# A change to a kernel

A Trainium2 kernel in raw Bass. Each change is traced through the code before it is run; then its result is given, and at the end why.

## The inputs

From the reference program:

~~~python
kernel_name = 'mk_decoder_preln_d1_seqx_r4_4fdc66'
~~~

The reference program's inputs, by name, type and shape:

~~~text
x: float32 [16, 256, 256]
ctx_1024: float32 [16, 77, 256]
L0_attn_W: float32 [256, 768]
L0_xattn_Wq: float32 [256, 256]
L0_xattn_bq: float32 [256]
L0_xattn_Wk: float32 [256, 256]
L0_xattn_bk: float32 [256]
L0_xattn_Wv: float32 [256, 256]
L0_xattn_bv: float32 [256]
L0_ffn_Wfc_s: float32 [256, 1024]
L0_ffn_bfc_s: float32 [1024]
L0_ffn_Wproj_s: float32 [1024, 256]
L0_ffn_bproj_s: float32 [256]
L0_ffn_Wr: float32 [256, 8]
L0_ffn_Wfc: float32 [8, 256, 1024]
L0_ffn_bfc: float32 [8, 1024]
L0_ffn_Wproj: float32 [8, 1024, 256]
L0_ffn_bproj: float32 [8, 256]
~~~

## The kernel

This version passes the check below. Parts that the changes do not touch are left out, as marked.

~~~python
from contextlib import ExitStack
import concourse.bass as bass
from concourse import mybir
F32 = mybir.dt.float32
F16 = mybir.dt.float16
I32 = mybir.dt.int32
U32 = mybir.dt.uint32
ALU = mybir.AluOpType
ACT = mybir.ActivationFunctionType
AX = mybir.AxisListType
ds = bass.ds
P = 128
LN_EPS = 1e-5
ATTN_EPS = 1e-6
W_SCALE = 256.0
# ... lines 16 to 21 stand in the diff
    B, S, D = x.shape
    CK = ctx_in.shape[1]
    E, _, H = fc.shape
    T = B * S
    TB = S // P
    TILES = T // P
    DK = D // P
    FC = H // P
# ... lines 30 to 33 left out
    ROW = D + E + 1
    HALVES = 2 * (E + 1)
    SCALE = float(D) ** -0.5 / (A_SCALE * A_SCALE)
# ... lines 37 to 48 left out
    with ExitStack() as stack:
        def sb(name, shape, dt):
            return stack.enter_context(nc.sbuf_tensor(name, shape, dt))
# ... lines 52 to 56 left out
        w2 = sb("w2_parts", [P, HALVES * 2048], F16)
        rows = sb("rows", [P, TILES, ROW], F32)
        rows16 = rows[:, :, :].bitcast(F16)
        rows_i = rows[:, :, :].bitcast(I32)
        stage1 = sb("stage_w1", [P, 1024], F32)
        stage2 = sb("stage_w2", [P, 4, 256], F32)
        ident = sb("ident", [P, P], F32)
        earlier = sb("earlier", [P, P], F16)
        ones16 = sb("ones16", [P, P], F16)
        NB1 = (E + 1) * FC
        bias_cols = sb("bias_columns", [P, NB1 + 2 * DK], F32)
        bq = bias_cols[:, NB1:NB1 + DK]
        bk = bias_cols[:, NB1 + DK:NB1 + 2 * DK]
        stats = sb("stats", [P, 3, TB, 6], F32)
        mv = sb("mean_var", [P, 3, TB, 2], F32)
        var_eps = sb("var_eps", [P, 3 * TB], F32)
# ... lines 73 to 89 stand in the diff
        FW = MW * TB + 512 + 1024 + 512 + 1024 + 1024 + 256
        fbuf = sb("expert_buffers", [P, FW], F32)
        at = [0]
        def cut(n):
            at[0] += n
            return fbuf[:, at[0] - n:at[0]]
        x2blk = cut(512).rearrange("p (t n) -> p t n", t=TB)
        xT = [cut(512).bitcast(F16).rearrange("p (l k n) -> p l k n", k=DK, l=2) for _ in range(2)]
        g32 = [cut(256) for _ in range(2)]
        gs = [cut(256).bitcast(F16).rearrange("p (l n) -> p l n", l=2) for _ in range(4)]
# ... lines 100 to 102 left out
        gate = [sb(f"gate{i}", [P, TB], F32) for i in range(2)]
        token = [sb(f"token{i}", [P, TB], I32) for i in range(SLOTS)]
        def words(w, first, halves):
            return w[:, first * 2048:(first + halves) * 2048].bitcast(F32)
        store = w2[:, 8 * 2048:16 * 2048].rearrange("p (b t l k n) -> p b t l k n", b=B, t=TB, l=2, k=DK)
        regions = [[words(w1, 12, 4), 0, 4096], [words(w1, 4, 4), 0, 4096], [words(w2, 4, 4), 0, 4096],
                   [words(w2, 0, 4), 0, 4096], [words(w1, 0, 4), 0, 4096]]
        def lend(n, pattern=None, **dims):
            for r in regions:
                if r[2] - r[1] >= n:
                    r[1] += n
                    ap = r[0][:, r[1] - n:r[1]]
# ... lines 115 to 122 stand in the diff
        halves16 = [h.bitcast(F16).rearrange("p (t l n) -> p t l n", t=TB, l=2) for h in halves32]
        xnT = [lend(DK * S).bitcast(F16).rearrange("p (t l k n) -> p t l k n", t=TB, l=2, k=DK) for _ in range(2)]
        expk = lend(TB * D, "p (t n) -> p t n", t=TB)
        expq = lend(DK * S, "p (k n) -> p k n", k=DK)
        kfeat = lend(TB * D, "p (t n) -> p t n", t=TB)
        qfeatT = lend(DK * S, "p (k n) -> p k n", k=DK)
# ... lines 129 to 135 stand in the diff
        fold_cols = lend(2 * DK + 1)
        v2 = lend(D)
        bv = lend(D)
        prob = lend(TB * CK, "p (t n) -> p t n", t=TB)
        probT = lend(S)
        wr = lend(DK * E, "p (k n) -> p k n", k=DK)
        wr16 = lend(DK * E).bitcast(F16).rearrange("p (k l n) -> p k l n", k=DK, l=2)
        pad_row = lend(ROW)
        bias_rows = lend(P)
        wq = xn[1]
        wkT, wqT = halves32[1].rearrange("p (k n) -> p k n", k=DK), xn[2]
        key_bias = fold_cols[:, 0:DK]
        row_cols = fold_cols[:, DK:2 * DK]
        row_bias = fold_cols[:, 2 * DK:2 * DK + 1]
# ... lines 150 to 152 left out
        def scratch(n):
            route[0][1] += n
            return scratch_words[:, route[0][1] - n:route[0][1]]
        TE = TILES * E
        def te(ap):
            return ap.rearrange("p (t e) -> p t e", e=E)
# ... lines 159 to 166 stand in the diff
        g1 = scratch(TILES)
        g2 = scratch(TILES)
        totals = scratch(TE).rearrange("p (e t) -> p e t", e=E)
        keep = scratch(TE).rearrange("p (e t) -> p e t", e=E)
        upto = scratch(TE).rearrange("p (e t) -> p e t", e=E)
        base = scratch(TE).rearrange("p (e t) -> p e t", e=E)
        place = te(scratch(TE))
        chosen = te(scratch(TE))
        dest_f = scratch(2 * TILES).rearrange("p (j t) -> p j t", j=2)
        nblk_i = scratch(E).bitcast(I32)
        nblk_i2 = scratch(E).bitcast(I32)
        nblk = scratch(E)
        ones_e = scratch(E)
        blk_end = scratch(E)
        first_row = scratch(E)
        past = scratch(NRT * E).rearrange("p (n e) -> p n e", e=E)
        iota_blk = scratch(NRT)
        iota_blk_i = scratch(NRT).bitcast(I32)
        blk_f = scratch(NRT)
        bank0 = pb("bank0", [P, 512])
        bank_kv = pb("bank_kv", [P, 2, 512])
        bank3 = pb("bank3", [P, 512])
        bank_st = pb("bank_st", [P, 2, 512])
# ... lines 190 to 203 stand in the diff
        biasT_ps = bank0[:, 0:NB1 + 2 * DK]
        count_ps = bank6[:, :].rearrange("p (j n) -> p j n", j=2)
        hid = [bank_st[:, c, :] for c in range(2)]
        ysum = [bank_kv[:, c, :].rearrange("p (t n) -> p t n", t=TB) for c in range(2)]
        s = {}
        for name in ("proj_loaded0 proj_loaded1 proj_hi proj_lo const_loaded x_loaded ctx_loaded w1_loaded w2_loaded "
# ... lines 210 to 221 stand in the diff
                     "y_stored0 y_stored1 y_added").split():
            s[name] = sem(name)
        block = stack.enter_context(nc.Block())
        def live(b):
            return not isinstance(b, int) or 0 <= b < B
        def got(eng, name, b):
            eng.wait_ge(s[name], b + 1)
        def got_if(eng, name, b):
            if isinstance(b, int):
                b = min(b, B - 1)
                if b < 0:
                    return
            eng.wait_ge(s[name], b + 1)
        def apart(eng):
            eng.wait_ge(s["ones_set"], 1)
# ... lines 237 to 261 left out
        def _(sp):
            def load(dst, src):
                sp.dma_start(dst, src).then_inc(s["const_loaded"], 16)
            sp.dma_start(rows[:, 0:TB, 0:D], tiles_of(x_rows, 0)).then_inc(s["x_loaded"], 16)
# ... lines 266 to 279 left out
            def load_half(half, before):
# ... lines 281 to 283 left out
                sp.wait_ge(s["w1_lo"], before)
                sp.dma_start(stage1[:, :], a).then_inc(s["w1_loaded"], 16)
                sp.wait_ge(s["w2_lo"], before)
# ... lines 287 to 292 left out
            def step(i):
# ... lines 294 to 310 left out
                if (isinstance(b, int) and 1 <= b < B) or not isinstance(b, int):
                    sp.wait_ge(s["x_loaded"], b * 16)
                    sp.dma_start(rows[:, ds(b * TB, TB), 0:D], tiles_of(x_rows, b)).then_inc(s["x_loaded"], 16)
# ... lines 314 to 319 left out
                if live(i - 1):
                    b = i - 1
                    sp.wait_ge(s["ctxT_done"], b)
                    sp.dma_start(ctx_sb[0:CK, :], ctx_in[ds(b, 1)].rearrange("b s d -> s (b d)"))\
                        .then_inc(s["ctx_loaded"], 16)
# ... lines 325 to 333 left out
            sp.wait_ge(s["logits_done"], B)
            sp.wait_ge(s["pads_stored"], PAD_STEPS * 16)
            def load_b2(G, e):
                sp.wait_ge(s["y_read"], G)
                src = bproj_s.rearrange("(a n) -> a n", a=1) if isinstance(e, int) else bproj[ds(e, 1)]
                sp.dma_start(b2blk, src.broadcast_to([P, D])).then_inc(s["b2_loaded"], 16)
# ... lines 340 to 342 left out
            def shared_block(G, parity):
                if isinstance(G, int) and G == 0:
                    sp.wait_ge(s["x2_stored"], B * 16)
# ... lines 346 to 355 left out
            sp.wait_ge(s["rows_sent"], 2 * TILES * 16)
# ... lines 357 to 359 left out
            def load_xT(n, parity):
                if not (isinstance(n, int) and n < 2):
                    sp.wait_ge(s["up_done"], FC * (n + (NSH - 1)))
                sp.dma_start_transpose(xT[parity].rearrange("p l k n -> p (l k) n"),
                                       rows16_dram[ds(n, 1)].rearrange("a r w -> (a r) w")).then_inc(s[f"xT_loaded{parity}"], 16)
# ... lines 365 to 381 left out
                        load_rows(2 * j + 4)
            load_xT(NRT - 1, (NRT - 1) % 2)
            load_b2(NRT - 2 + NSH, expert_of(NRT - 2))
# ... lines 385 to 390 stand in the diff
            pool.memset(earlier[:, :], 1.0).then_inc(s["pow_set"], 1)
            pool.wait_ge(s["pow_set"], 2)
            pool.affine_select(out=ident[:, :], in_=ident[:, :], compare_op=ALU.not_equal, fill=1.0,
                               base=0, pattern=[[-1, P]], channel_multiplier=1).then_inc(s["ident_set"], 1)
            pool.memset(pad_row.bitcast(I32)[:, ROW - 1:ROW], T).then_inc(s["pow_set"], 1)
            pool.wait_ge(s["pow_set"], 3)
            pool.affine_select(out=earlier[:, :], in_=earlier[:, :], compare_op=ALU.is_gt, fill=0.0,
                               base=0, pattern=[[1, P]], channel_multiplier=-1).then_inc(s["ident_set"], 1)
            def convert_lo(half, before):
                pool.wait_ge(s["w1_hi"], before + 1)
                pool.tensor_tensor(w1[:, ds(half * 2048 + 1024, 1024)], stage1[:, :], w1[:, ds(half * 2048, 1024)],
                                   ALU.subtract).then_inc(s["w1_lo"], 1)
            def step(i):
                if (half := half_of(i)) is not None:
                    convert_lo(half, half - 2 * E)
                if not isinstance(i, int) or i < B + LAG - 1:
                    pool.wait_ge(s["var_ready"], i + 3)
                    pool.tensor_tensor(rstd[:, :], var_eps[:, :], minus_half[:, :], ALU.pow)\
                        .then_inc(s["rstd_ready"], 1)
# ... lines 410 to 424 stand in the diff
                for j in range(2):
                    pool.indirect_dma_start(
                        out=rows_dram, out_offset=bass.IndirectOffsetOnAxis(ap=dest[:, j, t:t + 1].bitcast(U32), axis=0),
                        in_=rows[:, t, :], in_offset=None).then_inc(s["rows_sent"], 16)
            last_token = pool.to_reg(T - 1)
            def add_block(n, slot):
# ... lines 431 to 437 left out
                pool.tensor_tensor(carrier[:, :], minus_half[:, 0:1], minus_half[:, 0:1], ALU.add)\
                    .then_inc(s["carried"], 1)
                for t in range(TB):
                    pool.indirect_dma_start(
                        out=out_rows, out_offset=bass.IndirectOffsetOnAxis(ap=token[slot][:, t:t + 1].bitcast(U32), axis=0),
                        in_=ybuf[slot % 2][:, t, :], in_offset=None, bounds_check=last_token, oob_is_err=False,
                        compute_op=ALU.add).then_inc(s["y_added"], 16)
# ... lines 445 to 452 left out
        def _(act):
            def copy(dst, src, name):
                act.activation(dst, src, ACT.Copy).then_inc(s[name], 1)
            def convert_w1(half, before):
                act.wait_ge(s["w1_loaded"], (before + 1) * 16)
                act.activation(w1[:, ds(half * 2048, 1024)], stage1[:, :], ACT.Copy, scale=W_SCALE)
                act.activation(stage1[:, :], stage1[:, :], ACT.Copy, scale=W_SCALE).then_inc(s["w1_hi"], 1)
            def convert_w2(half, before):
                act.wait_ge(s["w2_loaded"], (before + 1) * 16)
                act.activation(w2[:, ds(half * 2048, 1024)], flat_stage[1], ACT.Copy, scale=W_SCALE)\
                    .then_inc(s["w2_hi"], 1)
            def high(n, b):
                got(act, f"xn{n + 1}_ready", b)
# ... lines 466 to 477 stand in the diff
                if live(i - 3):
                    b = i - 3
                    got(act, "smax_ready", b)
                    got_if(act, "pT_done", b - 1)
                    for t in range(TB):
                        op = act.activation(prob[:, t, :], sc_ps[:, t, :], ACT.Exp, bias=nbias[:, t:t + 1],
                                            scale=SCALE, accum_out=psum_p[:, t:t + 1])
                    op.then_inc(s["p_ready"], 1)
                if live(i - 4):
                    b = i - 4
                    got(act, "xn3_ready", b)
                    act.wait_ge(s["x2_stored"], (b + 1) * 16)
                    act.activation(rows16[:, ds(b * TB, TB), 0:D], xn[2], ACT.Copy, scale=A_SCALE)\
# ... lines 491 to 493 left out
                if live(i):
                    got(act, "kv_done", i)
                    got_if(act, "kfeat_ready", i - 1)
                    act.activation(expk, bank_kv[:, :, 0:D], ACT.Exp, scale=UNSCALE).then_inc(s["expk_ready"], 1)
                    got_if(act, "state_done", i - 1)
                    act.activation(kfeat, bank_kv[:, :, 0:D], ACT.Relu, scale=UNSCALE).then_inc(s["reluk_ready"], 1)
                    act.activation(vones[:, :, 0:D], bank_kv[:, :, D:2 * D], ACT.Copy, scale=UNSCALE)\
                        .then_inc(s["v_copied"], 1)
                if live(i - 3):
                    got(act, "pT_done", i - 3)
# ... lines 504 to 509 stand in the diff
                    got_if(act, "qfeat_ready", i - 1)
# ... lines 511 to 519 stand in the diff
                    act.wait_ge(s["wkT_done"], 1)
                    copy(wkT, wT_ps[0], "wkT_copied")
                    act.wait_ge(s["wqT_done"], 1)
                    copy(wqT, wT_ps[1], "wqT_copied")
# ... lines 524 to 533 stand in the diff
                        act.activation(key16[:, m, 0, :], k2T_ps[:, m, :], ACT.Identity, bias=key_bias[:, m:m + 1])
                    act.activation(row16[0:1, 0, :], row_ps[0:1, :], ACT.Identity, bias=row_bias[0:1, :])\
                        .then_inc(s["key_hi"], 1)
            high(0, 0)
            for k in range(DK):
                act.wait_ge(s[f"proj_loaded{k}"], 16)
                act.activation(proj16[:, k, 0, :], flat_stage[k][:, 0:3 * D], ACT.Copy, scale=W_SCALE)\
                    .then_inc(s["proj_hi"], 1)
            for i in range(-2, B + LAG + 1):
                step(i)
            act.wait_ge(s["route_step"], 1)
            act.activation(edlog, dlog, ACT.Exp).then_inc(s["exp_gate"], 1)
            def convert_last(half, w, stage, loaded, done):
                act.wait_ge(s[loaded], (HALVES - 2 * E + half + 1) * 16)
                act.activation(w[:, half * 2048:half * 2048 + 1024], stage, ACT.Copy, scale=W_SCALE).then_inc(s[done], 1)
            def body(G, parity, routed, before, at_start=False, slot=0, prior=None, nth=None):
                e = E
                if routed:
                    e = act.value_load(blk_expert[0:1, ds(G - NSH, 1)], min_val=0, max_val=E - 1)
                for f in range(FC):
                    got(act, "up_done", FC * G + f)
                    if not (isinstance(G, int) and FC * G + f < 2):
                        act.wait_ge(s["g_ready"], FC * G + (f - 1))
                    bias = bias_cols[:, ds(e * FC + f, 1)]
                    act.activation(g32[f % 2], hid[f % 2][:, 0:BLK], ACT.Gelu_apprx_tanh, bias=bias,
                                   scale=UNSCALE).then_inc(s["gelu_done"], 1)
                    if isinstance(G, int) and G < NSH:
                        if f == 2:
                            convert_last(G, w1, stage1[:, :], "w1_loaded", "w1_hi")
                        elif f == 4:
                            convert_last(G, w2, flat_stage[1], "w2_loaded", "w2_hi")
            act.wait_ge(s["logits_done"], B)
            stream(act, body)
# ... lines 567 to 572 stand in the diff
                    apart(dve)
                dve.wait_ge(s[name], count)
            def layer_norm(n, b):
                got_if(dve, f"hi{n + 1}_ready", b - 1)
                if n == 1 and isinstance(b, int) and b == 0:
                    dve.wait_ge(s["cols_done"], 1)
                for t in range(TB):
                    r = rows[:, ds(b * TB + t, 1), 0:D].rearrange("p a n -> p (a n)")
                    op = dve.tensor_scalar(xn[n][:, t, :], r, mv[:, n, t, 0:1],
                                           rstd[:, n * TB + t:n * TB + t + 1], ALU.subtract, ALU.mult)
                op.then_inc(s[f"xn{n + 1}_ready"], 1)
            def low(n, b):
                got(dve, f"hi{n + 1}_ready", b)
                dve.scalar_tensor_tensor(halves16[n][:, :, 1, :], xn[n], A_SCALE, halves16[n][:, :, 0, :],
                                         ALU.mult, ALU.subtract).then_inc(s[f"lo{n + 1}_ready"], 1)
            def split_w2(half, before):
# ... lines 589 to 601 stand in the diff
                    low(0, 0)
                    for k in range(DK):
                        dve.wait_ge(s["proj_hi"], k + 1)
                        op = dve.scalar_tensor_tensor(proj16[:, k, 1, :], flat_stage[k][:, 0:3 * D], W_SCALE,
                                                      proj16[:, k, 0, :], ALU.mult, ALU.subtract)
                    op.then_inc(s["proj_lo"], 1)
                if live(i - 3):
                    b = i - 3
                    got(dve, "scores_done", b)
                    got_if(dve, "p_ready", b - 1)
                    chain(dve.reduce_max(nmax[:, :], sc_ps, AX.X, negate=True), "smax_step", b + 1)
                    dve.tensor_scalar(nbias[:, :], nmax[:, :], SCALE, None, ALU.mult).then_inc(s["smax_ready"], 1)
                if live(i - 2):
                    low(1, i - 2)
                if live(i - 4):
                    b = i - 4
                    got(dve, "hi3_ready", b)
# ... lines 619 to 636 stand in the diff
                    got(dve, "reluk_ready", i)
                    dve.scalar_tensor_tensor(kfeat, expk, 1.0, kfeat, ALU.min, ALU.add).then_inc(s["kfeat_ready"], 1)
                if live(i + 1) and not (isinstance(i, int) and i == -1):
                    low(0, i + 1)
                if live(i - 3):
                    got(dve, "p_ready", i - 3)
                    dve.reciprocal(rinv[:, :], psum_p[:, :]).then_inc(s["rinv_ready"], 1)
                if live(i - 1):
                    b = i - 1
                    got(dve, "attn_done", b)
                    chain(dve.tensor_scalar(zden[:, :], bank_st[:, :, D], ATTN_EPS, None, ALU.add),
                          "z_step", 2 * b + 1)
                    chain(dve.reciprocal(zinv[:, :], zden[:, :]), "z_step", 2 * b + 2)
                    for t in range(TB):
                        r = rows[:, ds(b * TB + t, 1), 0:D].rearrange("p a n -> p (a n)")
                        op = dve.scalar_tensor_tensor(r, bank_st[:, t, 0:D], zinv[:, t:t + 1], r, ALU.mult, ALU.add)
                    op.then_inc(s["x1_ready"], 1)
                if live(i):
                    got(dve, "reluq_ready", i)
                    dve.scalar_tensor_tensor(qfeatT, expq, 1.0, qfeatT, ALU.min, ALU.add).then_inc(s["qfeat_ready"], 1)
# ... lines 657 to 665 left out
                if norms:
                    for n, b in norms:
# ... lines 668 to 670 left out
                        else:
                            got(dve, "x1_ready" if n == 1 else "x2_ready", b)
                        for t in range(TB):
                            r = rows[:, ds(b * TB + t, 1), 0:D].rearrange("p a n -> p (a n)")
                            op = dve.bn_stats(stats[:, n, t, :], r)
                    chain(op, "sums_step", i + 3, own=True)
                    for n, b in norms:
                        for t in range(TB):
                            op = dve.bn_aggr(mv[:, n, t, :], stats[:, n, t, :])
                    chain(op, "stats_step", i + 3)
                    dve.tensor_scalar(var_eps[:, :].rearrange("p (n t) -> p n t", n=3), mv[:, :, :, 1], LN_EPS, None,
                                      ALU.add).then_inc(s["var_ready"], 1)
                if live(i - 2):
                    b = i - 2
                    got(dve, "key_hi", b)
                    for m in range(DK):
                        dve.scalar_tensor_tensor(key16[:, m, 1, :], k2T_ps[:, m, :], key_bias[:, m:m + 1],
# ... lines 688 to 695 stand in the diff
            dve.memset(mv[:, :, :, :], 1.0)
            dve.memset(vones[:, :, D:D + 1], 1.0)
            dve.memset(sixteen, A_SCALE).then_inc(s["sixteen_set"], 1)
            dve.memset(ones16[:, :], 1.0).then_inc(s["ones_set"], 1)
            dve.wait_ge(s["ones_set"], 1)
            for i in range(-2, B + LAG + 1):
                step(i)
            def then(op):
                route_count[0] += 1
# ... lines 705 to 718 stand in the diff
                if part == 0:
                    dve.wait_ge(s["exp_gate"], 1)
                    then(dve.tensor_scalar(gden, edlog, 1.0, None, ALU.add))
                    then(dve.reciprocal(g1, gden))
                elif part == 1:
                    then(dve.tensor_tensor(g2, g1, edlog, ALU.mult))
                    dve.tensor_tensor(gated, hot[0], over_e(g1), ALU.mult)
                elif part == 2:
                    then(dve.tensor_tensor(chosen, hot[1], over_e(g2), ALU.mult))
                    then(dve.tensor_tensor(rows[:, :, D:D + E], gated, chosen, ALU.add))
                elif part == 3:
                    dve.wait_ge(s["counts_done"], 1)
                    then(dve.tensor_copy(totals, count_ps[:, 1, :].rearrange("p (t e) -> p e t", e=E)))
                elif part == 4:
                    then(dve.tensor_tensor_scan(upto.rearrange("p e t -> p (e t)"), keep.rearrange("p e t -> p (e t)"),
# ... lines 734 to 764 left out
            def evacuate(G, parity, shared, prior=None):
# ... lines 766 to 780 left out
                if shared:
                    dve.wait_ge(s["x2blk_loaded"], 16 * (G + 1))
                    dve.tensor_tensor(ybuf[parity], ybuf[parity], x2blk, ALU.add).then_inc(s["y_ready"], 1)
# ... lines 784 to 827 left out
        def _(pe):
            def tile(t):
                return slice(t * P, (t + 1) * P)
            PASSES = ((0, 0), (0, 1), (1, 0))
# ... lines 832 to 836 left out
            def fold_weights():
                pe.wait_ge(s["wkT_copied"], 1)
                pe.wait_ge(s["wqT_copied"], 1)
# ... lines 840 to 842 left out
                op.then_inc(s["fold_done"], 1)
# ... lines 844 to 852 left out
                op.then_inc(s["cols_done"], 1)
            def step(i):
# ... lines 855 to 864 left out
                if live(i - 3):
                    b = i - 3
                    pe.wait_ge(s["turned2"], 16 * (b + 1))
                    got(pe, "key_ready", b)
                    got(pe, "v2_ready", b)
                    if isinstance(b, int) and b == 0:
                        pe.wait_ge(s["sixteen_set"], 1)
                    for t in range(TB):
                        for l in range(2):
                            pe.matmul(sc_ps[:, t, :], sixteen[0:1, :], row16[0:1, l, :], start=l == 0, stop=False)
                        for k in range(DK):
                            for a, c in PASSES:
# ... lines 877 to 882 stand in the diff
                    pe.wait_ge(s["turned1"], 16 * (i + 1))
                    for t in range(TB):
                        for k in range(DK):
                            for a, c in PASSES:
                                op = pe.matmul(bank_kv[:, t, :], xnT[0][:, t, a, k, :], proj16[:, k, c, D:3 * D],
                                               start=(k, a, c) == (0, 0, 0), stop=(k, a, c) == (DK - 1, 1, 0))
                    op.then_inc(s["kv_done"], 1)
                    got_if(pe, "reluq_ready", i - 1)
                    for m in range(DK):
                        for k in range(DK):
                            for a, c in PASSES:
# ... lines 894 to 896 left out
                    op.then_inc(s["q_done"], 1)
                if isinstance(i, int) and i == 0:
                    pe.wait_ge(s["const_loaded"], 9 * 16)
                    n = NB1 + 2 * DK
                    pe.transpose(biasT_ps, bias_rows[0:n, :], ident[0:n, 0:n]).then_inc(s["biasT_done"], 1)
                    transpose_weight(wT_ps[0], wk).then_inc(s["wkT_done"], 1)
                    transpose_weight(wT_ps[1], wq).then_inc(s["wqT_done"], 1)
                if live(i - 3):
                    got(pe, "p_ready", i - 3)
                    for t in range(TB):
                        op = pe.transpose(pT_ps[0:CK, tile(t)], prob[:, t, :], ident[:, :])
                    op.then_inc(s["pT_done"], 1)
                if live(i - 1):
                    b = i - 1
                    got(pe, "state_copied", b)
                    got(pe, "qfeat_ready", b)
                    for t in range(TB):
                        for m in range(DK):
# ... lines 915 to 929 stand in the diff
                    if isinstance(b, int) and b == 0:
                        pe.wait_ge(s["bias_ready"], 1)
                    got_if(pe, "x2_ready", b - 1)
                    for t in range(TB):
                        op = pe.matmul(pv_ps[:, t, :], probT[0:CK, tile(t)], v2[0:CK, :], start=True, stop=True)
# ... lines 935 to 961 stand in the diff
                    op.then_inc(s["logits_done"], 1)
            pe.wait_ge(s["ident_set"], 1)
            for i in range(-2, B + LAG + 1):
                step(i)
            def up(G, parity, e, f):
# ... lines 967 to 969 left out
                for k in range(DK):
                    w_hi, w_lo = (w1[:, ds(e * 4096 + (k * 2048 + part * 1024 + f * P), P)] for part in range(2))
# ... lines 972 to 995 left out
            def body(G, parity, routed, before, at_start=False, slot=0, prior=None, nth=None):
                def expert_of(n):
                    return pe.value_load(blk_expert[0:1, ds(n, 1)], min_val=0, max_val=E - 1)
                if isinstance(G, int) and G == NSH:
                    pe.wait_ge(s["routed"], 1)
                    pe.wait_ge(s["w1_lo"], HALVES)
# ... lines 1002 to 1007 left out
                for f in range(FC):
                    if f == 0 and routed:
                        pe.wait_ge(s[f"xT_loaded{parity}"], 16 * nth)
                    if f == 2 and isinstance(G, int) and G == NSH:
                        pe.wait_ge(s["w2_lo"], HALVES)
                    up(G, parity, e, f)
                    if f >= 2:
                        down(G, parity, e, f - 2)
# ... lines 1016 to 1022 stand in the diff
                        pe.matmul(count_ps[:, 0, :], earlier[:, :], picked, start=True, stop=True)
                        pe.matmul(count_ps[:, 1, :], ones16[:, :], picked, start=True, stop=True)\
                            .then_inc(s["counts_done"], 1)
                if is_last(G):
                    for f in range(FC - 2, FC):
                        down(G, parity, e, f)
            pe.wait_ge(s["x1_ready"], B)
            pe.wait_ge(s["w1_lo"], 2)
            pe.wait_ge(s["w2_lo"], 2)
# ... lines 1032 to 1049 left out
~~~

## The check

Each version is built for the chip and then run in the instruction-level simulator with its race detector on. The run must end, and the outputs must be finite and agree with the reference within bounds. A version can fail by a data race, a semaphore race, a deadlock, NaN or inf, wrong values, a read of memory that it has not written, or a refusal by the build. The simulator fills memory that was never written with NaN and refuses most reads of bytes that still belong to an earlier tile.

## Change 1, to the kernel above

~~~diff
--- before.py
+++ after.py
@@ -16,6 +16,7 @@
 A_SCALE = 16.0
 UNSCALE = 1.0 / (W_SCALE * A_SCALE)
 LAG = 4
+TOP_STEPS = {19: range(0, 15), 20: range(15, 16)}
 SLOTS = 4
 def decoder_layer(nc, x, ctx_in, attn_w, wq_in, bq_in, wk_in, bk_in, wv_in, bv_in,
                   fc_s, bfc_s, proj_s, bproj_s, wr_in, fc, bfc, proj, bproj, out):
@@ -73,17 +74,14 @@
         minus_half = sb("minus_half", [P, 3 * TB], F32)
         carrier = sb("wait_carrier", [P, 1], F32)
         rstd = sb("rstd", [P, 3 * TB], F32)
+        shift = sb("shift", [P, TB], F32)
         nmax = sb("nmax", [P, TB], F32)
         nbias = sb("nbias", [P, TB], F32)
         psum_p = sb("p_sum", [P, TB], F32)
         rinv = sb("rinv", [P, TB], F32)
         zden = sb("z_den", [P, TB], F32)
         zinv = sb("z_inv", [P, TB], F32)
-        lg = sb("logits", [P, TB, E], F32)
-        max8 = sb("max8", [P, TB, 8], F32)
-        max8_at = sb("max8_at", [P, TB, 8], U32)
-        top = sb("top_values", [P, TILES, 2], F32)
-        top_f = sb("top_experts", [P, TILES, 2], F32)
+        top = sb("top_values", [P, 2, TILES], F32)
         dest = sb("dest_rows", [P, 2, TILES], I32)
         blk_expert = sb("block_expert", [P, NRT], I32)
         MW = ROW - D
@@ -115,8 +113,11 @@
                     return ap.rearrange(pattern, **dims) if pattern else ap
             raise ValueError("no room")
         proj16 = lend(DK * 3 * D).bitcast(F16).rearrange("p (k l n) -> p k l n", k=DK, l=2)
-        fold = lend(DK * D, "p (k n) -> p k n", k=DK)
-        wk = lend(DK * D, "p (k n) -> p k n", k=DK)
+        fold16 = lend(DK * D).bitcast(F16).rearrange("p (k l n) -> p k l n", k=DK, l=2)
+        wk32 = lend(DK * D)
+        wk = wk32.rearrange("p (k n) -> p k n", k=DK)
+        wv16 = wk32.bitcast(F16).rearrange("p (k l n) -> p k l n", k=DK, l=2)
+        row16_cols = lend(DK).bitcast(F16).rearrange("p (k l) -> p k l", k=DK)
         wv = lend(DK * D, "p (k n) -> p k n", k=DK)
         xn = [lend(TB * D, "p (t n) -> p t n", t=TB) for _ in range(3)]
         halves32 = [lend(TB * D) for _ in range(2)]
@@ -129,7 +130,7 @@
         vones = lend(TB * (D + 1), "p (t n) -> p t n", t=TB)
         state = lend(DK * (D + 1), "p (k n) -> p k n", k=DK)
         ctx_sb = lend(D)
-        ctxT = lend(DK * CK, "p (k n) -> p k n", k=DK)
+        ctxT16 = lend(DK * CK).bitcast(F16).rearrange("p (k l n) -> p k l n", k=DK, l=2)
         key16 = lend(DK * CK).bitcast(F16).rearrange("p (k l n) -> p k l n", k=DK, l=2)
         row16 = lend(CK).bitcast(F16).rearrange("p (l n) -> p l n", l=2)
         sixteen = lend(P // 2).bitcast(F16)
@@ -159,8 +160,10 @@
         hot = [te(scratch(TE)) for _ in range(2)]
         gated = te(scratch(TE))
         picked = scratch(TE).bitcast(F16)[:, 0:TE]
-        iota_te = te(scratch(TE))
-        iota_i = scratch(TE).bitcast(I32)
+        logits = te(scratch(TE))
+        place_at = scratch(TILES)
+        below_i = scratch(E).bitcast(I32)
+        below_e = scratch(E)
         dlog = scratch(TILES)
         edlog = scratch(TILES)
         gden = scratch(TILES)
@@ -190,14 +193,14 @@
         bank6 = pb("bank6", [P, 512])
         bank7 = pb("bank7", [P, 512])
         qps = bank3[:, :].rearrange("p (k n) -> p k n", k=DK)
-        ctxT_ps = bank7[:, 0:DK * CK].rearrange("p (k n) -> p k n", k=DK)
+        ctxT_ps = bank6[:, 256:256 + DK * CK].rearrange("p (k n) -> p k n", k=DK)
         k2T_ps = bank7[:, 256:256 + DK * CK].rearrange("p (k n) -> p k n", k=DK)
         row_ps = bank7[:, 256 + DK * CK:256 + DK * CK + CK]
         v2_ps = bank7[:, 0:D]
         sc_ps = bank7[:, 0:TB * CK].rearrange("p (t n) -> p t n", t=TB)
         pT_ps = bank7[:, 0:S]
         pv_ps = bank0[:, :].rearrange("p (t n) -> p t n", t=TB)
-        lg_ps = bank6[:, 0:TB * E].rearrange("p (t n) -> p t n", t=TB)
+        lg_ps = bank6[:, 0:TILES * E].rearrange("p (t n) -> p t n", t=TILES)
         wT_ps = [bank7[:, :].rearrange("p (k n) -> p k n", k=DK), bank6[:, :].rearrange("p (k n) -> p k n", k=DK)]
         fold_ps = bank7[:, :].rearrange("p (k n) -> p k n", k=DK)
         cols_ps = bank6[:, 0:2 * DK + 1]
@@ -210,12 +213,12 @@
                      "x2_stored pads_stored ones_set ident_set pow_set biasT_done bias_ready sixteen_set wr_hi wr_ready "
                      "sums_step stats_step var_ready rstd_ready xn1_ready xn2_ready xn3_ready "
                      "hi1_ready hi2_ready hi3_ready lo1_ready lo2_ready lo3_ready turned1 turned2 turned3 "
-                     "kv_done q_done expk_ready v_copied expq_ready reluk_ready reluq_ready kfeat_ready qfeat_ready "
+                     "shift_ready kv_done q_done expk_ready v_copied expq_ready reluk_ready reluq_ready kfeat_ready qfeat_ready "
                      "state_done state_copied attn_done z_step x1_ready "
-                     "wkT_done wqT_done wkT_copied wqT_copied fold_done cols_done fold_ready "
-                     "ctxT_done ctxT_copied k2v2_done key_hi key_ready v2_ready "
+                     "wkT_done wqT_done wkT_copied wqT_copied fold_done cols_done fold_hi wv_hi cols_hi fold_ready "
+                     "ctxT_done ctxT_hi ctxT_lo k2v2_done key_hi key_ready v2_ready "
                      "scores_done smax_step smax_ready p_ready rinv_ready pT_done pT_copied pv_done x2_ready "
-                     "logits_done logits_copied max_step top_step top_ready w1_hi w2_hi w1_lo w2_lo "
+                     "logits_done top_step below_set w1_hi w2_hi w1_lo w2_lo "
                      "route_step route_iota exp_gate counts_done picked_ready routed rows_sent "
                      "up_done gelu_done g_hi g_ready down_done y_read y_ready "
                      "meta_taken carried meta_loaded xT_loaded0 xT_loaded1 x2blk_loaded b2_loaded "
@@ -385,6 +388,7 @@
             load_b2(NRT - 1 + NSH, expert_of(NRT - 1))
         @block.gpsimd
         def _(pool):
+            pool.iota(below_i, [[1, E]], base=-E, channel_multiplier=0).then_inc(s["below_set"], 1)
             pool.memset(minus_half[:, :], -0.5)
             pool.memset(pad_row, 0.0).then_inc(s["pow_set"], 1)
             pool.memset(ident[:, :], 0.0).then_inc(s["pow_set"], 1)
@@ -410,15 +414,14 @@
             steps(pool, step, LAG, B)
             pool.wait_ge(s["logits_done"], B)
             pool.wait_ge(s["lo3_ready"], B)
-            pool.iota(iota_i, [[0, TILES], [1, E]], base=0, channel_multiplier=0).then_inc(s["route_iota"], 1)
             pool.iota(iota_blk_i, [[1, NRT]], base=0, channel_multiplier=0).then_inc(s["route_iota"], 1)
             pool.memset(keep, 1.0).then_inc(s["route_iota"], 1)
             pool.memset(ones_e, 1.0)
-            pool.wait_ge(s["route_iota"], 3)
+            pool.wait_ge(s["route_iota"], 2)
             pool.memset(keep[:, :, 0:1], 0.0).then_inc(s["route_iota"], 1)
             pool.iota(rows_i[:, :, ROW - 1], [[P, TILES]], base=0, channel_multiplier=1)\
                 .then_inc(s["route_iota"], 1)
-            pool.wait_ge(s["route_iota"], 5)
+            pool.wait_ge(s["route_iota"], 4)
             pool.wait_ge(s["routed"], 1)
             pool.wait_ge(s["pads_stored"], PAD_STEPS * 16)
             for t in range(TILES):
@@ -466,12 +469,22 @@
                 if not (isinstance(b, int) and b == 0):
                     act.wait_ge(s[f"turned{n + 1}"], 16 * b)
                 act.activation(halves16[n][:, :, 0, :], xn[n], ACT.Copy, scale=A_SCALE).then_inc(s[f"hi{n + 1}_ready"], 1)
+            def norm_first(b):
+                act.wait_ge(s["shift_ready"], b)
+                got(act, "lo1_ready", b - 1)
+                for t in range(TB):
+                    op = act.activation(xn[0][:, t, :], rows[:, b * TB + t, 0:D], ACT.Identity,
+                                        bias=shift[:, t:t + 1], scale=rstd[:, t:t + 1])
+                op.then_inc(s["xn1_ready"], 1)
             def step(i):
                 if live(i - 1):
                     got(act, "state_done", i - 1)
                     copy(state, bank_st[:, :, 0:D + 1], "state_copied")
                 if live(i - 2):
                     high(1, i - 2)
+                if live(i - 2):
+                    got(act, "ctxT_done", i - 2)
+                    copy(ctxT16[:, :, 0, :], ctxT_ps, "ctxT_hi")
                 half = half_of(i)
                 if half is not None:
                     convert_w1(half, half - 2 * E)
@@ -504,6 +517,7 @@
                     got_if(act, "pv_done", i - 4)
                     copy(probT[0:CK, :], pT_ps[0:CK, :], "pT_copied")
                 if live(i + 1) and not (isinstance(i, int) and i == -1):
+                    norm_first(i + 1)
                     high(0, i + 1)
                 if live(i):
                     got(act, "q_done", i)
@@ -511,9 +525,6 @@
                     act.activation(expq, qps, ACT.Exp, scale=UNSCALE).then_inc(s["expq_ready"], 1)
                     got_if(act, "attn_done", i - 1)
                     act.activation(qfeatT, qps, ACT.Relu, scale=UNSCALE).then_inc(s["reluq_ready"], 1)
-                if live(i - 2):
-                    got(act, "ctxT_done", i - 2)
-                    copy(ctxT, ctxT_ps, "ctxT_copied")
                 if isinstance(i, int) and i == 0:
                     act.wait_ge(s["biasT_done"], 1)
                     copy(bias_cols[:, :], biasT_ps, "bias_ready")
@@ -524,10 +535,13 @@
                     act.activation(wr16[:, :, 0, :], wr, ACT.Copy, scale=W_SCALE).then_inc(s["wr_hi"], 1)
                 if isinstance(i, int) and i == 1:
                     act.wait_ge(s["fold_done"], 1)
-                    act.activation(fold, fold_ps, ACT.Copy, scale=A_SCALE)
+                    act.activation(fold16[:, :, 0, :], fold_ps, ACT.Copy, scale=A_SCALE).then_inc(s["fold_hi"], 1)
+                    act.wait_ge(s["wkT_done"], 1)
+                    act.activation(wv16[:, :, 0, :], wv, ACT.Copy, scale=W_SCALE).then_inc(s["wv_hi"], 1)
                     act.wait_ge(s["cols_done"], 1)
-                    act.activation(fold_cols, cols_ps, ACT.Copy, scale=A_SCALE).then_inc(s["fold_ready"], 1)
-                    act.wait_ge(s["fold_ready"], 1)
+                    act.activation(row16_cols[:, :, 0], cols_ps[:, DK:2 * DK], ACT.Copy, scale=A_SCALE)
+                    act.activation(fold_cols, cols_ps, ACT.Copy, scale=A_SCALE).then_inc(s["cols_hi"], 1)
+                    act.wait_ge(s["cols_hi"], 1)
                 if live(i - 2):
                     got(act, "k2v2_done", i - 2)
                     for m in range(DK):
@@ -567,6 +581,7 @@
         @block.vector
         def _(dve):
             route_count = [0]
+            top_count = [0]
             def chain(op, name, count, own=False):
                 op.then_inc(s[name], 1)
                 if own:
@@ -589,13 +604,40 @@
                 dve.wait_ge(s["w2_hi"], before + 1)
                 dve.scalar_tensor_tensor(w2[:, ds(half * 2048 + 1024, 1024)], flat_stage[1], W_SCALE,
                                          w2[:, ds(half * 2048, 1024)], ALU.mult, ALU.subtract).then_inc(s["w2_lo"], 1)
+            def top_two(batches):
+                ts = slice(batches[0] * TB, (batches[-1] + 1) * TB)
+                n = (batches[-1] + 1 - batches[0]) * TB
+                values, best, second, part = logits[:, ts, :], hot[0][:, ts, :], hot[1][:, ts, :], chosen[:, ts, :]
+                at, at_e = place_at[:, ts], place_at[:, ts].rearrange("p (t a) -> p t a", a=1).broadcast_to([P, n, E])
+                below = below_e[:, :].rearrange("p (a e) -> p a e", a=1).broadcast_to([P, n, E])
+                def of(j):
+                    return top[:, j, ts].rearrange("p (t a) -> p t a", a=1).broadcast_to([P, n, E])
+                got(dve, "logits_done", batches[-1])
+                if batches[0] == 0:
+                    dve.wait_ge(s["below_set"], 1)
+                    count_top(dve.tensor_copy(below_e, below_i))
+                count_top(dve.tensor_scalar(values, lg_ps[:, ts, :], UNSCALE, None, ALU.mult))
+                count_top(dve.tensor_reduce(top[:, 0, ts], values, AX.X, ALU.max))
+                for j, out_hot in enumerate((best, second)):
+                    count_top(dve.tensor_tensor(part, values, of(j), ALU.is_equal))
+                    count_top(dve.tensor_tensor(part, part, below, ALU.mult))
+                    count_top(dve.tensor_reduce(at, part, AX.X, ALU.min))
+                    count_top(dve.tensor_tensor(out_hot, below, at_e, ALU.is_equal))
+                    if j == 0:
+                        count_top(dve.scalar_tensor_tensor(values, best, -3.0e38, values, ALU.mult, ALU.add))
+                        count_top(dve.tensor_reduce(top[:, 1, ts], values, AX.X, ALU.max))
+            def count_top(op):
+                top_count[0] += 1
+                chain(op, "top_step", top_count[0])
             def step(i):
-                if live(i - 5):
-                    got(dve, "logits_done", i - 5)
-                    dve.tensor_scalar(lg[:, :, :], lg_ps, UNSCALE, None, ALU.mult).then_inc(s["logits_copied"], 1)
                 if live(i + 1) or live(i - 2) or live(i - 4):
                     dve.wait_ge(s["rstd_ready"], i + 2)
-                for n, b in ((1, i - 2), (2, i - 4), (0, i + 1)):
+                if i == -1:
+                    layer_norm(0, 0)
+                elif live(i + 1):
+                    dve.scalar_tensor_tensor(shift[:, :], mv[:, 0, :, 0], -1.0, rstd[:, 0:TB], ALU.mult, ALU.mult)\
+                        .then_inc(s["shift_ready"], 1)
+                for n, b in ((1, i - 2), (2, i - 4)):
                     if live(b):
                         layer_norm(n, b)
                 if isinstance(i, int) and i == -1:
@@ -619,18 +661,12 @@
                     dve.scalar_tensor_tensor(rows16[:, ds(b * TB, TB), D:2 * D], xn[2], A_SCALE,
                                              rows16[:, ds(b * TB, TB), 0:D], ALU.mult, ALU.subtract)\
                         .then_inc(s["lo3_ready"], 1)
-                if live(i - 5):
-                    b = i - 5
-                    apart(dve)
-                    got(dve, "logits_copied", b)
-                    for t in range(TB):
-                        op = dve.max(max8[:, t, :], lg[:, t, :])
-                    chain(op, "max_step", b + 1, own=True)
-                    for t in range(TB):
-                        op = dve.max_index(max8_at[:, t, :], max8[:, t, :], lg[:, t, :])
-                    chain(op, "top_step", b + 1)
-                    dve.tensor_copy(top[:, ds(b * TB, TB), :], max8[:, :, 0:2])
-                    dve.tensor_copy(top_f[:, ds(b * TB, TB), :], max8_at[:, :, 0:2]).then_inc(s["top_ready"], 1)
+                if i in TOP_STEPS:
+                    top_two(TOP_STEPS[i])
+                if live(i - 2):
+                    got(dve, "ctxT_hi", i - 2)
+                    dve.tensor_tensor(ctxT16[:, :, 1, :], ctxT_ps, ctxT16[:, :, 0, :], ALU.subtract)\
+                        .then_inc(s["ctxT_lo"], 1)
                 if (half := half_of(i)) is not None:
                     split_w2(half, half - 2 * E)
                 if live(i):
@@ -688,8 +724,17 @@
                                                  key16[:, m, 0, :], ALU.add, ALU.subtract)
                     dve.scalar_tensor_tensor(row16[0:1, 1, :], row_ps[0:1, :], row_bias[0:1, :], row16[0:1, 0, :],
                                              ALU.add, ALU.subtract).then_inc(s["key_ready"], 1)
-                    dve.tensor_tensor(v2[0:CK, :], v2_ps[0:CK, :], bv[0:CK, :], ALU.add).then_inc(s["v2_ready"], 1)
+                    dve.scalar_tensor_tensor(v2[0:CK, :], v2_ps[0:CK, :], 1.0 / W_SCALE, bv[0:CK, :],
+                                             ALU.mult, ALU.add).then_inc(s["v2_ready"], 1)
                 if isinstance(i, int) and i == 1:
+                    dve.wait_ge(s["fold_hi"], 1)
+                    dve.scalar_tensor_tensor(fold16[:, :, 1, :], fold_ps, A_SCALE, fold16[:, :, 0, :],
+                                             ALU.mult, ALU.subtract)
+                    dve.wait_ge(s["wv_hi"], 1)
+                    dve.scalar_tensor_tensor(wv16[:, :, 1, :], wv, W_SCALE, wv16[:, :, 0, :], ALU.mult, ALU.subtract)
+                    dve.wait_ge(s["cols_hi"], 1)
+                    dve.scalar_tensor_tensor(row16_cols[:, :, 1], cols_ps[:, DK:2 * DK], A_SCALE, row16_cols[:, :, 0],
+                                             ALU.mult, ALU.subtract).then_inc(s["fold_ready"], 1)
                     dve.wait_ge(s["wr_hi"], 1)
                     dve.scalar_tensor_tensor(wr16[:, :, 1, :], wr, W_SCALE, wr16[:, :, 0, :], ALU.mult, ALU.subtract)\
                         .then_inc(s["wr_ready"], 1)
@@ -705,14 +750,9 @@
                 chain(op, "route_step", route_count[0])
             def over_e(ap):
                 return ap.rearrange("p (t a) -> p t a", a=1).broadcast_to([P, TILES, E])
-            dve.wait_ge(s["top_ready"], B)
-            then(dve.tensor_tensor(dlog, top[:, :, 1], top[:, :, 0], ALU.subtract))
-            dve.wait_ge(s["route_iota"], 4)
-            dve.tensor_copy(iota_te.rearrange("p t e -> p (t e)"), iota_i)
+            then(dve.tensor_tensor(dlog, top[:, 1, :], top[:, 0, :], ALU.subtract))
+            dve.wait_ge(s["route_iota"], 3)
             then(dve.tensor_copy(iota_blk, iota_blk_i))
-            for j in range(2):
-                op = dve.tensor_tensor(hot[j], iota_te, top_f[:, :, j:j + 1].broadcast_to([P, TILES, E]), ALU.is_equal)
-            then(op)
             dve.tensor_tensor(picked.rearrange("p (t e) -> p t e", e=E), hot[0], hot[1], ALU.add)\
                 .then_inc(s["picked_ready"], 1)
             def route(part):
@@ -877,6 +917,14 @@
                                 op = pe.matmul(sc_ps[:, t, :], xnT[1][:, t, a, k, :], key16[:, k, c, :],
                                                start=False, stop=(k, a, c) == (DK - 1, 1, 0))
                     op.then_inc(s["scores_done"], 1)
+                if live(i - 2):
+                    b = i - 2
+                    pe.wait_ge(s["ctx_loaded"], (b + 1) * 16)
+                    if b == 0:
+                        pe.wait_ge(s["fold_ready"], 1)
+                    for k in range(DK):
+                        op = pe.transpose(ctxT_ps[:, k, :], ctx_sb[0:CK, tile(k)], ident[0:CK, 0:CK])
+                    op.then_inc(s["ctxT_done"], 1)
                 if live(i):
                     if isinstance(i, int) and i == 0:
                         pe.wait_ge(s["proj_lo"], 1)
@@ -915,15 +963,6 @@
                             op = pe.matmul(bank_st[:, t, 0:D + 1], qfeatT[:, m, tile(t)], state[:, m, :],
                                            start=m == 0, stop=m == DK - 1)
                     op.then_inc(s["attn_done"], 1)
-                if live(i - 2):
-                    b = i - 2
-                    pe.wait_ge(s["ctx_loaded"], (b + 1) * 16)
-                    got_if(pe, "pT_copied", b - 1)
-                    if isinstance(b, int) and b == 0:
-                        pe.wait_ge(s["fold_ready"], 1)
-                    for k in range(DK):
-                        op = pe.transpose(ctxT_ps[:, k, :], ctx_sb[0:CK, tile(k)], ident[0:CK, 0:CK])
-                    op.then_inc(s["ctxT_done"], 1)
                 if live(i - 3):
                     b = i - 3
                     got(pe, "pT_copied", b)
@@ -935,27 +974,34 @@
                     op.then_inc(s["pv_done"], 1)
                 if live(i - 2):
                     b = i - 2
-                    got(pe, "ctxT_copied", b)
+                    got(pe, "ctxT_lo", b)
                     for m in range(DK):
                         for k in range(DK):
-                            pe.matmul(k2T_ps[:, m, :], fold[:, k, tile(m)], ctxT[:, k, :], start=k == 0, stop=k == DK - 1)
+                            for a, c in PASSES:
+                                pe.matmul(k2T_ps[:, m, :], fold16[:, k, a, tile(m)], ctxT16[:, k, c, :],
+                                          start=(k, a, c) == (0, 0, 0), stop=(k, a, c) == (DK - 1, 1, 0))
                     for k in range(DK):
-                        pe.matmul(row_ps[0:1, :], row_cols[:, k:k + 1], ctxT[:, k, :], start=k == 0, stop=k == DK - 1)
+                        for a, c in PASSES:
+                            pe.matmul(row_ps[0:1, :], row16_cols[:, k, a:a + 1], ctxT16[:, k, c, :],
+                                      start=(k, a, c) == (0, 0, 0), stop=(k, a, c) == (DK - 1, 1, 0))
                     for k in range(DK):
-                        op = pe.matmul(v2_ps[0:CK, :], ctxT[:, k, :], wv[:, k, :], start=k == 0, stop=k == DK - 1)
+                        for a, c in PASSES:
+                            op = pe.matmul(v2_ps[0:CK, :], ctxT16[:, k, a, :], wv16[:, k, c, :],
+                                           start=(k, a, c) == (0, 0, 0), stop=(k, a, c) == (DK - 1, 1, 0))
                     op.then_inc(s["k2v2_done"], 1)
                 if isinstance(i, int) and i == 1:
                     fold_weights()
                 if live(i - 4):
                     b = i - 4
                     pe.wait_ge(s["turned3"], 16 * TB * (b + 1))
+                    if b == TOP_STEPS[20][0]:
+                        pe.wait_ge(s["top_step"], 2)
                     if isinstance(b, int) and b == 0:
                         pe.wait_ge(s["wr_ready"], 1)
-                    got_if(pe, "logits_copied", b - 1)
                     for t in range(TB):
                         for k in range(DK):
                             for a, c in PASSES:
-                                op = pe.matmul(lg_ps[:, t, :],
+                                op = pe.matmul(lg_ps[:, b * TB + t, :],
                                                store[:, ds(b, 1), t, a, k, :].rearrange("p b n -> p (b n)"),
                                                wr16[:, k, c, :], start=(k, a, c) == (0, 0, 0),
                                                stop=(k, a, c) == (DK - 1, 1, 0))
@@ -1016,7 +1062,6 @@
                     elif before is not None:
                         down(G - 1, 1 - parity, e_before, FC - 2 + f)
                     if f == 1 and isinstance(G, int) and G == 0:
-                        pe.wait_ge(s["logits_copied"], B)
                         pe.wait_ge(s["ident_set"], 2)
                         pe.wait_ge(s["ones_set"], 1)
                         pe.wait_ge(s["picked_ready"], 1)
~~~

### Trace

1. Hunks in order.
 - `TOP_STEPS`: steps 19 and 20.
 - `shift` added; `lg`, `max8`, `max8_at`, `top_f` removed; `top` becomes [P,2,TILES].
 - Lends: `fold16`, `wk32` viewed as `wk` and `wv16`, `row16_cols` (2 words), `ctxT16`.
 - Scratch: `logits`, `place_at`, `below_i`, `below_e`; the iota pair goes.
 - PSUM: `ctxT_ps` moves from bank7 to bank6 columns 256 up; `lg_ps` widens to TILES*E.
 - Semaphores: seven added, four removed.
 - Pool: early iota; `route_iota` counts lowered.
 - ACT: `norm_first`, early `ctxT_hi`, fold, wv and column halves.
 - DVE: `top_two`, `shift`, `ctxT_lo`, low halves, `v2` scaling.
 - PE: earlier ctx transposes, three-pass matmuls, `top_step` wait, `logits_copied` waits removed.

2. Sizes. `range(15, 16)` at step 20 with `range(-2, B + LAG + 1)` fits B=16. `w1` columns e*4096 + k*2048 + part*1024 fit D=256, H=1024, FC=8. `xT` (512 words, two halves, DK=2) fits 256-token blocks, so TB=2 and TILES=32. `count_ps` halves of 256 fit E=8. `row_ps` needs 3*CK ≤ 256; CK=77 gives 231. Then `lg_ps` is bank6 0:256 and `ctxT_ps` 256:410, disjoint.

3. Does the lend area overflow or misalign? Region 0 takes 1536+512+512+2+512 = 3074, then `xn[0]` to 3586; `xn[1]` no longer fits and opens region 1. Region 1 holds xn[1], xn[2], halves, xnT, expk, expq = exactly 4096. The rest fits region 2 (about 3601) and the tail of region 0. The DMA transpose destinations `xnT` start at words 2048 and 2560 of region 1, so the 32-byte rule in the Trainium skill's "DMA: Bandwidth & Descriptors" holds. There is room.

4. Scratch is now touched early: `below_i` at Pool's first instruction, `logits` at step 19. Can it share bytes with a lend? The lines defining `route` and `scratch_words` are left out. The printed regions cover w1 halves 0–7 and 12–15 and w2 0–7, with `store` on w2 8–15; w1 8–11 is unclaimed. The printed lines show no overlap; this remains the least visible point.

5. `norm_first(b)`, ACT at step b-1. First trip b=1: `shift_ready` ≥ 1 comes from DVE step 0, and `lo1_ready` ≥ 1 from `low(0, 0)` at step -1, the last DVE reader of `xn[0]`. `xn1_ready` is 1 from DVE's `layer_norm(0, 0)`; ACT's `high(0, 0)` has waited for it before ACT adds any. For b=15, `shift_ready` is 15 and `xn1_ready` reaches 16, as `high(0, 15)` asks. Two engines increment it, but in a forced order.

6. Can Pool overwrite `rstd`, or DVE `shift`, while ACT reads? Pool waits `var_ready` i+3, posted at the end of DVE step i. Earlier in that step `low(0, i + 1)` waits `hi1_ready`, which follows ACT's normalization. Both overwrites are ordered. ACT's read of `rows` precedes DVE's x1 update through hi1, lo1, `turned1`, kv and `attn_done`; the x load precedes it through statistics and `shift_ready`. Value: x*rstd - mean*rstd, correct.

7. Fold at step 1. ACT writes `wv16` over `wk` after `wkT_done`, the transpose that reads `wk`. The PE's `const_loaded` wait came before that transpose, so `wv` is loaded too. DVE waits `fold_hi`, `wv_hi`, `cols_hi` before each low half. `fold_ready` then covers ACT and DVE reads of bank7 `fold_ps` and bank6 `cols_ps`, and PE waits for it at b=0 before transposing into bank6. Each DVE instruction has at most one PSUM input, which "PSUM — Partial Sum Buffer" in the Trainium skill allows. The lines computing `cols_ps` are left out; the printed waits are on `wkT` and `wqT`.

8. The removed `got_if(pe, "pT_copied", b - 1)` guarded bank7. Does k2v2 now overwrite `pT_ps` early? At step i the pv block runs `got(pe, "pT_copied", b)` with b = i-3, the same count, before k2v2. At i=2 there is no pT, and `fold_ready` guards. Covered.

9. Bank6 per step, say i=10. PE transposes ctx 8; ACT reads on `ctxT_done`; DVE reads on `ctxT_hi`; PE waits `ctxT_lo` before k2v2, and the logits of batch 6 write bank6 after that. So no PE write meets an ACT or DVE read. The next transposes follow in PE order, when nobody reads bank6. `start` clears bits, not data, and no group is open across another, so earlier logits survive. Rewriting `ctxT16` follows `ctxT_done`, behind the previous k2v2 on PE.

10. A new cycle? PE step i needs `ctx_loaded` i-1; SP issues it at its step i-1 after `ctxT_done` i-2, from PE step i-1. ACT waits `ctxT_done` early; PE reaches it after scores of i-3, whose `key_ready` and `v2_ready` come from DVE step i-1. DVE's `ctxT_lo` follows hi3, which ACT posts without anything from PE's later part of that step. No cycle in the printed lines; parts of SP's step are left out.

11. Scales: 16*fold times unscaled ctx gives the 16x key as before; the row likewise; `v2` has 256 and is multiplied by `1.0 / W_SCALE`. The passes drop only low times low. Shapes agree: `row16_cols[:, k, a:a+1]` is [128,1], `ctxT16[:, k, c, :]` [128,77].

12. `top_two` at step 19: waits `logits_done` ≥ 15, from PE step 18. `top_step` 1 is the `below_e` copy, 2 the read of `lg_ps` over tiles 0–29. PE's batch 15 waits for 2, so bank6 is free of the reader. DVE does not need batch 15 until step 20, which waits 16. No deadlock.

13. Selection: `part` is -8+index at maxima and 0 elsewhere; the minimum picks the lowest index; `below == at` makes the one-hot. The winner is pushed to about -3e38, finite, and the second pass repeats. Each op is chained with its own wait, so the in-place reads are ordered. The positional order of `tensor_reduce(out, in, AX.X, ALU.max)` has no printed precedent; the Trainium skill does not say.

14. Tail. `route_iota`: block iota 1, keep 2, zero column 3, rows 4; DVE's 3 and Pool's 2 and 4 match the lowered counts. `dlog` is still `route_step` 1 for ACT. PE's count matmuls overwrite `lg_ps` only after `picked_ready`, issued after the last chained `top_two`, so the removed `logits_copied` wait is replaced.

15. Weighing: no fault found. The riskiest new access is bank6 shared by ctx transposes and kept logits, closed by `got(pe, "ctxT_lo", b)` and the `top_step` wait. Residual doubt lies in the unseen scratch placement and the reduce call's argument order. The forecast is a pass.

Verdict before the run: it passes the check (chance of passing: 80 in 100).

### Result

The version passed the check. It also gave the right result on a Trainium2 chip.

## Why change 1 passed

A near version failed with a data race:

~~~text
PsumBankConflict: PSUM bank conflict (core 0): PE WRITE(bank6) and the earlier DVE READ(bank6) both use PSUM bank 6, partitions 0-31, and nothing orders them: the earlier instruction is DVE instruction #612 and engine PE is only synchronized with DVE instructions through #610.
Prior Instruction I-6334 : DVE TensorScalarPtr wait:S[top_step]>=1 out=[dt.float32@w1_parts_set+9216:[[18432, 128], [1, 240]]] in=[dt.float32@bank6_set:[[512, 128], [1, 240]], 0.000244140625] op0=AluOpType.mult reverse0=False op1=AluOpType.bypass reverse1=False apply_transpose=False is_tensor_scalar_addr=False is_scalar_tensor_tensor=False is_tensor_tensor_scan=False negate_second_output=False  update:S[top_step]++1
[cut]
~~~

From that version to this one:

~~~diff
--- before.py
+++ after.py
@@ -995,4 +995,6 @@
                     b = i - 4
                     pe.wait_ge(s["turned3"], 16 * TB * (b + 1))
+                    if b == TOP_STEPS[20][0]:
+                        pe.wait_ge(s["top_step"], 2)
                     if isinstance(b, int) and b == 0:
                         pe.wait_ge(s["wr_ready"], 1)
~~~

Bank 6 is the place that could break. `lg_ps` now keeps the logits of all 32 tiles in columns 0 to 255, and the per-batch `logits_copied` handshake is gone. `TOP_STEPS` makes DVE read tiles 0 to 29 at step 19 once `logits_done` reaches 15, while PE's step 19 is about to write batch 15 into tiles 30 and 31.

The columns are disjoint, 0 to 239 against 240 to 255, but the rule is by bank. The Trainium skill's "PSUM — Partial Sum Buffer" says that two engines on one bank and quadrant collide even at disjoint columns. The message applies the same rule: "both use PSUM bank 6".

`if b == TOP_STEPS[20][0]:` with `pe.wait_ge(s["top_step"], 2)` orders them. Count 1 is the `below_e` copy. Count 2 is posted by `count_top(dve.tensor_scalar(values, lg_ps[:, ts, :], ...))`.

The near version lacks only those two lines. Its message names that read: it waits on `top_step` 1, covers 240 columns, and is DVE #612, while PE is synchronized only through #610. In the earlier kernel `got_if(pe, "logits_copied", b - 1)` protected the bank.

At steps up to 18 DVE does not read logits. The context transposes share the bank but are drained through `got(pe, "ctxT_lo", b)` before the logits matmuls.

The trace in hindsight. The forecast was right. Step 12 decided it: it counted `top_step` 1 and 2 and placed the read of `lg_ps` ahead of batch 15, which the near version's message confirms.

Step 4 rested on left-out lines. The message puts `logits` at `w1_parts_set+9216`; counted in words, that is 8192 plus four scratch pieces of 256, which likely places the scratch at the start of `w1` half 8, the unclaimed area. Steps 7 and 10 left unseen lines open; the pass shows no fault there. The argument order of `tensor_reduce` in step 13 is settled by the pass and the right chip result.

To carry over. When a per-batch copy out of PSUM is replaced by one read of many batches, check that each later matmul into that bank and quadrant is ordered after that read, for instance by a wait on it or on a later compute instruction of its engine, or by an explicit drain of that engine whose increment is waited for, even where the columns are disjoint, and where the wait is on the read, recount which increment of the semaphore belongs to it.
